# A change to a kernel

A Trainium2 kernel in Tile for eight cores. Each change is traced through the code before it is run; then its result is given, and at the end why.

## The inputs

From the reference program:

~~~python
kernel_name = 'mk_adj_resnorm_d4_adj_r2_c8d3b8'
~~~

The reference program's inputs, by name, type and shape, before any split over the cores:

~~~text
x: bfloat16 [8192, 64]
adj: bfloat16 [8192, 8192]
L0_gnn_W: bfloat16 [64, 64]
L1_gnn_t: bfloat16 [1]
L2_gnn_W_weight: bfloat16 [64, 64]
L2_gnn_W_bias: bfloat16 [64]
L3_gnn_W_gat: bfloat16 [64, 64]
L3_gnn_a_gat: bfloat16 [128, 1]
L3_gnn_w_ih_e: bfloat16 [192, 128]
L3_gnn_w_hh_e: bfloat16 [192, 64]
L3_gnn_b_ih_e: bfloat16 [192]
L3_gnn_b_hh_e: bfloat16 [192]
L3_gnn_w_ih_n: bfloat16 [192, 64]
L3_gnn_w_hh_n: bfloat16 [192, 64]
L3_gnn_b_ih_n: bfloat16 [192]
L3_gnn_b_hh_n: bfloat16 [192]
~~~

## The kernel

This version passes the check below.

~~~python
from concourse import mybir
import concourse.bass as bass
from concourse.masks import make_identity
bf = mybir.dt.bfloat16
f32 = mybir.dt.float32
ALU = mybir.AluOpType
ACTF = mybir.ActivationFunctionType
AX = mybir.AxisListType.X
EPS = 1e-5
FLOOR = 2.0 ** -63
NEG = -9000000000000000.0
GROUPS = [list(range(8))]
def input_shard_spec():
    return {
        "adj": (("core_a", "core_b", "hbm"), None),
        "x": (("core_a", "core_b", "hbm"), None),
    }
def kernel(tc, ins, outs):
    nc = tc.nc
    adj, x, out = ins["adj"], ins["x"], outs[0]
    V, S, P, T = nc.vector, nc.scalar, nc.gpsimd, nc.tensor
    adj_v = adj[:, :].rearrange("(p b) j -> b p j", b=8)
    from contextlib import ExitStack
    with ExitStack() as es:
        sb = es.enter_context(tc.sbuf_pool(name="sb", bufs=1))
        natp = es.enter_context(tc.sbuf_pool(name="natp", bufs=5))
        ps = es.enter_context(tc.psum_pool(name="ps", bufs=1))
        def bank(k, shape, dt, nm):
            return ps.tile(shape, dt, name=nm, offset=2048 * k)
        ptn = [0]
        def pt_tile(shape, dt, nm):
            ptn[0] += 1
            return bank(1 + ptn[0] % 5, shape, dt, nm)
        YG = [(b, b + 1) for b in range(8)]
        YS = [sb.tile([128, 8, 4, 64], bf, name=f"ys{h}", tag=f"e{h}") for h in range(2)]
        X2 = [sb.tile([128, 8, 4, 64], bf, name=f"x2a{h}", tag=f"x2a{h}") for h in range(2)]
        ccm = (tc.collective(
            replica_groups=GROUPS,
            shared_outs=[t[:] for t in YS + X2],
            sems=len(YG) + 3))
        cc = ccm.__enter__()
        sems = list(cc.sems)
        def bcast(dst, src, pat="R p b f -> S p R b f"):
            s = sems.pop(0)
            inc = cc.remote_dma_broadcast_einops(dst, src, remote_sem=s, repeat=pat)
            cc.wait_inc(s, inc, acquire=[dst])
        S.preload_act_table_set("natural_log_exp_and_others")
        ET = mybir.EngineType
        ms = tc.manual_schedule(engines={ET.PE, ET.DVE, ET.Activation, ET.SP, ET.Pool})
        ms.__enter__()
        xs = sb.tile([128, 8, 64], bf, name="xs", tag="xs")
        S.dma_start(out=xs[:], in_=x[:, :].rearrange("(p b) d -> p b d", b=8))
        w0 = sb.tile([64, 64], bf, name="w0")
        S.dma_start(out=w0[:], in_=ins["L0_gnn_W"][:, :])
        w2 = sb.tile([64, 64], bf, name="w2")
        w2a = sb.tile([65, 64], bf, name="w2a")
        wg = sb.tile([64, 64], bf, name="wg")
        av = sb.tile([64, 2], bf, name="av")
        wie = sb.tile([96, 2, 128], bf, name="wie")
        whh = sb.tile([96, 3, 2, 64], bf, name="whh")
        bb = sb.tile([1, 4, 192], bf, name="bb")
        dgb = sb.tile([128, 8], bf, name="dgb")
        pid = nc.sync.partition_id()
        dv = adj[:, bass.ds(pid * 1024, 1024)]
        dv = bass.AP(tensor=dv.tensor, offset=dv.offset, ap=[[8 * 8193, 128], [8193, 8]], runtime_checks=dv.runtime_checks)
        small = [(wie[:], ins["L3_gnn_w_ih_e"][:, :].rearrange("(s p) k -> p s k", p=96))]
        for k, nm in enumerate(["L3_gnn_w_hh_e", "L3_gnn_w_hh_n", "L3_gnn_w_ih_n"]):
            small.append((whh[:, k, :, :], ins[nm][:, :].rearrange("(s p) k -> p s k", p=96)))
        small += [(wg[:], ins["L3_gnn_W_gat"][:, :]),
                  (w2[:], ins["L2_gnn_W_weight"][:, :]),
                  (w2a[64:65, :], ins["L2_gnn_W_bias"][:].rearrange("(o n) -> o n", o=1)),
                  (av[:], ins["L3_gnn_a_gat"][:, 0].rearrange("(s d) -> d s", d=64))]
        for k, nm in enumerate(["L3_gnn_b_ih_e", "L3_gnn_b_hh_e", "L3_gnn_b_ih_n", "L3_gnn_b_hh_n"]):
            small.append((bb[:, k, :], ins[nm][:].rearrange("(o n) -> o n", o=1)))
        small.append((dgb[:], dv))
        nat = []
        for n in range(32):
            b, q = n // 4, n % 4
            t = natp.tile([128, 2048], bf, name="nat", tag="nat")
            nat.append(t)
            if n == 31:
                nc.sync.dma_start(out=t[:, 0:1024], in_=adj_v[b][:, 6144:7168])
                nc.sync.dma_start(out=t[:, 1024:2048], in_=adj_v[b][:, 7168:8192])
            else:
                nc.sync.dma_start(out=t[:], in_=adj_v[b][:, q * 2048:(q + 1) * 2048])
            if 3 <= n < 3 + len(small):
                nc.sync.dma_start(out=small[n - 3][0], in_=small[n - 3][1])
        ident = sb.tile([128, 128], bf, name="ident")
        make_identity(nc, ident[:])
        zero = sb.tile([128, 512], bf, name="zero", tag="zero")
        V.memset(zero[:], 0.0)
        cst = sb.tile([128, 4], f32, name="cst")
        V.memset(cst[:, 0:1], EPS * EPS / 0.81)
        V.memset(cst[:, 1:2], EPS)
        wsum = sb.tile([64, 2], f32, name="wsum")
        w0c = sb.tile([64, 64], bf, name="w0c")
        xm = sb.tile([128, 8], f32, name="xm")
        xc = sb.tile([128, 8, 64], f32, name="xc", tag="xc")
        xT = sb.tile([66, 1024], bf, name="xT", tag="xT")
        y = sb.tile([128, 8, 64], f32, name="y", tag="y")
        w2s = sb.tile([128, 64], bf, name="w2s")
        GB = [(0, 2), (2, 4), (4, 8)]
        Zg = [bank([0, 6, 7][g], [128, b1 - b0, 64], f32, f"Z{g}") for g, (b0, b1) in enumerate(GB)]
        Z = [Zg[g][:, b - b0, :] for g, (b0, b1) in enumerate(GB) for b in range(b0, b1)]
        def prep_x():
            ptx = pt_tile([64, 1024], bf, "ptx")
            for b in range(8):
                T.transpose(ptx[:, b * 128:(b + 1) * 128], xs[:, b, :], ident[:])
            V.reduce_sum(wsum[:, 0:1], w0[:], axis=AX)
            V.tensor_scalar(wsum[:, 1:2], wsum[:, 0:1], -1.0 / 64, None, ALU.mult)
            V.tensor_scalar(w0c[:], w0[:], wsum[:, 1:2], None, ALU.add)
            S.copy(xT[0:64, :], ptx[:])
        def prep_y():
            pty = pt_tile([128, 8, 64], f32, "pty")
            for b in range(8):
                T.matmul(pty[:, b, :], xT[0:64, b * 128:(b + 1) * 128], w0c[:], start=True, stop=True)
            S.copy(y[:], pty[:])
        def prep_xc():
            V.reduce_sum(xm[:], xs[:], axis=AX)
            V.tensor_scalar(xm[:], xm[:], -1.0 / 64, None, ALU.mult)
            V.tensor_tensor(xc[:], xs[:], xm[:].unsqueeze(2).to_broadcast([128, 8, 64]), ALU.add)
        def prep_z():
            for g, (b0, b1) in enumerate(GB):
                T.matmul(Zg[g][:].rearrange("p b d -> p (b d)"), ident[:], zero[:, 0:64 * (b1 - b0)], start=True,
                         stop=False, skip_group_check=True)
        def prep_w2():
            ptw = pt_tile([128, 64], bf, "ptw")
            T.transpose(ptw[0:64, :], w2[:], ident[0:64, 0:64])
            T.transpose(ptw[64:128, :], w2[:], ident[0:64, 0:64])
            S.copy(w2s[:], ptw[:])
            S.copy(w2a[0:64, :], ptw[0:64, :])
        NA, NB = 256, 194
        wp = sb.tile([96, 2, 64], bf, name="wp")
        wl = sb.tile([96, 2], f32, name="wl")
        wA = sb.tile([128, NA], bf, name="wA")
        wB = sb.tile([128, NB], bf, name="wB")
        wAn = sb.tile([128, NA], bf, name="wAn")
        wBn = sb.tile([128, NB], bf, name="wBn")
        hA = sb.tile([65, NA], bf, name="hA")
        hB = sb.tile([65, 256], bf, name="hB")
        wgT = sb.tile([64, 64], bf, name="wgT")
        whT = sb.tile([64, 3, 192], bf, name="whT")
        ga = sb.tile([1, 66], f32, name="ga")
        gb = sb.tile([1, 64], bf, name="gb")
        br = sb.tile([1, 2, 256], bf, name="br")
        bs = sb.tile([1, 2, 64], f32, name="bs")
        dia = sb.tile([128, 8], f32, name="dia")
        dpos = sb.tile([128, 8], f32, name="dpos")
        dplus = sb.tile([128, 8], f32, name="dplus")
        hd = sb.tile([128, 8], f32, name="hd")
        d1 = sb.tile([128, 8], f32, name="d1")
        mhalf = sb.tile([128, 8], f32, name="mhalf")
        def w_a():
            for t in (wp, wA, wB, hA, hB, ga, gb):
                P.memset(t[:], 0.0)
            P.memset(mhalf[:], -0.5)
        def w_a2():
            P.tensor_scalar(wl[:], wie[:, :, 63], -1.0, None, ALU.mult)
            for s in range(2):
                P.tensor_scalar(wp[:, s, 1:64], wie[:, s, 0:63], wl[:, s:s + 1], None, ALU.add)
        def w_b():
            ptp = pt_tile([64, 192], bf, "ptp")
            for s in range(2):
                T.transpose(ptp[:, s * 96:(s + 1) * 96], wp[:, s, :], ident[0:96, 0:96])
            S.copy(wA[0:64, 0:192], ptp[:])
        def w_c():
            ptg = pt_tile([64, 64], bf, "ptg")
            T.transpose(ptg[:], wg[:], ident[0:64, 0:64])
            S.copy(wgT[:], ptg[:])
        def w_d():
            pth = pt_tile([64, 3, 192], bf, "pth")
            for k in range(3):
                for s in range(2):
                    T.transpose(pth[:, k, s * 96:(s + 1) * 96], whh[:, k, s, :], ident[0:96, 0:96])
            S.copy(whT[:], pth[:])
        def w_e():
            ptA = pt_tile([64, 192], f32, "ptA")
            T.matmul(ptA[:], wgT[:], whT[:, 2, :], start=True, stop=True)
            S.copy(wB[64:128, 0:192], ptA[:])
        def w_f():
            ptB = pt_tile([1, 64], f32, "ptB")
            T.matmul(ptB[:], av[:, 0:1], wgT[:], start=True, stop=True)
            S.copy(ga[:, 1:65], ptB[:])
            P.tensor_scalar(ga[:, 65:66], ga[:, 64:65], -1.0, None, ALU.mult)
            P.tensor_scalar(gb[:, 1:64], ga[:, 1:64], ga[:, 65:66], None, ALU.add)
        def w_g():
            ptC = pt_tile([64, 2], f32, "ptC")
            T.matmul(ptC[:, 0:1], gb[:], ident[0:1, 0:1], start=True, stop=True)
            S.copy(wB[0:64, 192:193], ptC[:, 0:1])
            P.memset(wB[0:1, 193:194], 1.0)
        def w_h():
            P.tensor_scalar(wAn[:], wA[:], -1.0, None, ALU.mult)
            P.tensor_scalar(wBn[:], wB[:], -1.0, None, ALU.mult)
        def w_i(k):
            t = (hA, hB)[k]
            P.tensor_copy(t[0:64, 0:128], whT[:, k, 0:128])
            P.tensor_scalar(t[0:64, 128:192], whT[:, k, 128:192], 0.5, None, ALU.mult)
            P.tensor_copy(t[0:64, 192:256], t[0:64, 128:192])
        def w_j(k):
            P.tensor_tensor(br[:, k, 0:128], bb[:, 2 * k, 0:128], bb[:, 2 * k + 1, 0:128], ALU.add)
            P.tensor_scalar(bs[:, k, :], bb[:, 2 * k + 1, 128:192], 0.5, None, ALU.mult)
            P.tensor_copy(br[:, k, 192:256], bs[:, k, :])
            P.tensor_tensor(br[:, k, 128:192], bs[:, k, :], bb[:, 2 * k, 128:192], ALU.add)
        def w_k():
            P.tensor_copy(dia[:], dgb[:])
            P.tensor_scalar(dpos[:], dia[:], 0.0, None, ALU.is_gt)
            P.tensor_scalar(dplus[:], dia[:], 0.0, None, ALU.max)
            P.tensor_scalar(hd[:], dia[:], 0.5, None, ALU.mult)
            P.tensor_scalar(d1[:], dia[:], 1.0, None, ALU.add)
        def w_x():
            P.memset(xT[64:65, :], 1.0)
        prep = {27: w_x, 0: w_a, 7: w_a2, 9: w_b, 10: prep_w2, 11: w_c, 12: w_d, 13: w_e, 14: w_f, 15: lambda: w_i(0),
                16: w_g, 17: lambda: w_i(1), 19: lambda: w_j(0), 21: lambda: w_j(1), 23: w_h, 25: w_k}
        AT = [sb.tile([128, 8, 8, 128], bf, name=f"at{R}") for R in range(8)]
        mins = sb.tile([128, 64], f32, name="mins")
        dacc = sb.tile([128, 8, 8], f32, name="dacc")
        V.memset(dacc[:], 0.0)
        deg = sb.tile([128, 8], f32, name="deg")
        dinv = sb.tile([128, 8], f32, name="dinv")
        lnd = sb.tile([128, 8], f32, name="lnd")
        yso = sb.tile([128, 8, 64], bf, name="yso", tag="yso")
        def l0_unit(ib, jb):
            for R in range(8):
                T.matmul(Z[ib], AT[R][:, ib, jb, :], YS[jb // 4][:, R, jb % 4, :],
                         start=False, stop=False, skip_group_check=True)
        units = {}
        for ib in range(8):
            for jb in range(8):
                units[ib, jb] = max(4 * ib + 4, 4 * jb + 10)
        def emit_units(n, k, test=lambda ib, jb: True):
            av_ = sorted((ib // 2 if ib < 4 else 2, units[ib, jb], ib, jb) for ib, jb in units if units[ib, jb] <= n and test(ib, jb))
            for _, _, ib, jb in av_[:k]:
                l0_unit(ib, jb)
                del units[ib, jb]
        def deg_a(b):
            V.reduce_sum(deg[:, b:b + 1], dacc[:, b, :], axis=AX)
            V.tensor_scalar(lnd[:, b:b + 1], deg[:, b:b + 1], 1.0, FLOOR, ALU.add, ALU.max)
            S.activation(lnd[:, b:b + 1], lnd[:, b:b + 1], ACTF.Ln)
            S.activation(dinv[:, b:b + 1], lnd[:, b:b + 1], ACTF.Exp, scale=-0.5)
        def deg_b(b):
            V.scalar_tensor_tensor(dinv[:, b:b + 1], deg[:, b:b + 1], -1.0, dinv[:, b:b + 1], ALU.is_gt, ALU.mult)
            V.tensor_scalar(yso[:, b, :], y[:, b, :], dinv[:, b:b + 1], None, ALU.mult)
            bcast(YS[b // 4][:, :, b % 4:b % 4 + 1, :], yso[:, b:b + 1, :])
        dve_sum = {1, 9, 17, 25}
        pool_sum = {2, 4, 6, 8, 10, 12, 14, 16, 18, 20, 22, 24, 26, 29}
        def trans(n, r2):
            b, q = n // 4, n % 4
            t, R = nat[n], q * 2 + r2
            pt = pt_tile([128, 1024], bf, "pt")
            for k in range(8):
                T.transpose(pt[:, k * 128:(k + 1) * 128], t[:, r2 * 1024 + k:(r2 + 1) * 1024:8], ident[:])
            def evac():
                V.tensor_scalar(AT[R][:, b, :, :].rearrange("p k i -> p (k i)"), pt[:], 0.0, None,
                                ALU.add, ALU.min, accum_out=mins[:, b * 8 + R:b * 8 + R + 1])
            return evac
        def dsum(eng, n, lo, hi, slot):
            b, q = n // 4, n % 4
            o = dacc[:, b, slot:slot + 1]
            if eng is S:
                jk = sb.tile([128, 2048], bf, name="jka", tag="G1a", bufs=1)
                S.activation(jk[:, lo:hi], nat[n][:, lo:hi], ACTF.Copy, accum_out=o)
            else:
                jk = sb.tile([128, hi - lo if eng is P else 2048], bf, name="jkv", tag="jkv" if eng is V else "HTs", bufs=1)
                eng.tensor_scalar(jk[:, 0:hi - lo], nat[n][:, lo:hi], 1.0, None, ALU.mult, ALU.add, accum_out=o)
        def psum_(n):
            b, q = n // 4, n % 4
            pa = sb.tile([128, 1024], f32, name="padd", tag="usq", bufs=1)
            P.tensor_tensor(pa[:], nat[n][:, 0:1024], nat[n][:, 1024:2048], ALU.add)
            def fin():
                jk = sb.tile([128, 2048], bf, name="jka", tag="G1a", bufs=1)
                S.activation(jk[:, 0:1024], pa[:], ACTF.Copy, accum_out=dacc[:, b, q:q + 1])
            return fin
        for n in range(31):
            b, q = n // 4, n % 4
            if n == 0:
                prep_x()
            if n in prep:
                prep[n]()
            fin = psum_(n) if n in pool_sum else None
            ev = [trans(n, 0), trans(n, 1)]
            if n == 0:
                prep_z()
            if n == 1:
                prep_y()
            ev[0]()
            if q == 0 and b:
                deg_a(b - 1)
            if n == 30:
                dsum(S, n, 0, 1024, 3)
            elif fin:
                fin()
            elif n not in dve_sum:
                dsum(S, n, 0, 2048, q)
            if n == 30:
                dsum(V, n, 1024, 2048, 2)
            ev[1]()
            if q == 0 and b:
                deg_b(b - 1)
            if n in dve_sum:
                dsum(V, n, 0, 2048, q)
            if n == 2:
                prep_xc()
            emit_units(n, 2 if n < 20 else 3)
        dsum(V, 31, 0, 1024, 4)
        ev = [trans(31, 0), trans(31, 1)]
        dsum(S, 31, 1024, 1536, 5)
        dsum(V, 31, 1536, 2048, 6)
        deg_a(7)
        ev[0]()
        deg_b(7)
        ev[1]()
        for k in range(2):
            nc.sync.dma_start(out=(hA, hB)[k][64:65, :], in_=br[:, k, :])
        emit_units(99, 99, lambda ib, jb: ib < 4 and jb < 7)
        emit_units(99, 8, lambda ib, jb: jb < 7)
        x2f = sb.tile([128, 8, 64], f32, name="x2f", tag="x2f")
        x2b = sb.tile([128, 8, 64], bf, name="x2b", tag="xs")
        usq = sb.tile([128, 16, 64], f32, name="usq", tag="usq")
        u, sq = usq[:, 0:8, :], usq[:, 8:16, :]
        st = sb.tile([128, 16, 8], f32, name="st")
        def bg(ap, b0, b1):
            return ap[:, b0:b1].unsqueeze(2).to_broadcast([128, b1 - b0, 64])
        def bc(ap, h):
            return bg(ap, 4 * h, 4 * h + 4)
        for g, (b0, b1) in enumerate(GB):
            emit_units(99, 99, lambda ib, jb: b0 <= ib < b1)
            bl, gs = range(b0, b1), slice(b0, b1)
            for b in bl:
                T.matmul(Z[b], ident[:], yso[:, b, :], start=False, stop=(b == b1 - 1), skip_group_check=True)
            for b in bl:
                V.scalar_tensor_tensor(u[:, b, :], Z[b], dinv[:, b:b + 1], xc[:, b, :], ALU.mult, ALU.add)
            for b in bl:
                V.scalar_tensor_tensor(sq[:, b, :], u[:, b, :], 1.0, u[:, b, :], ALU.mult, ALU.mult,
                                       accum_out=st[:, 0, b:b + 1])
            S.activation(st[:, 1, gs], st[:, 0, gs], ACTF.Ln, scale=(0.81 + EPS) / (64 * 0.81), bias=cst[:, 0:1])
            S.activation(st[:, 2, gs], st[:, 1, gs], ACTF.Exp, scale=-0.5)
            V.tensor_tensor(x2b[:, gs, :], u[:, gs, :], bg(st[:, 2, :], b0, b1), ALU.mult)
            bcast(X2[b0 // 4][:, :, b0 % 4:b0 % 4 + b1 - b0, :], x2b[:, gs, :])
            P.tensor_tensor(x2f[:, gs, :], u[:, gs, :], bg(st[:, 2, :], b0, b1), ALU.mult)
        def new_exchange(outs_, n):
            nonlocal ccm, cc
            ccm.__exit__(None, None, None)
            ccm = tc.collective(replica_groups=GROUPS, shared_outs=[t[:] for t in outs_], sems=n)
            cc = ccm.__enter__()
            sems.extend(cc.sems)
        X3 = [sb.tile([128, 8, 4, 66], bf, name=f"x3a{h}", tag=f"e{h}") for h in range(2)]
        new_exchange(X3, 3)
        HT = [bank(2 + h, [128, 512], f32, f"HT{h}") for h in range(2)]
        HTs = sb.tile([128, 1024], bf, name="HTs", tag="HTs")
        H = [bank([1, 4][h], [128, 4, 64], f32, f"H{h}") for h in range(2)]
        x3b = sb.tile([128, 8, 66], bf, name="x3b")
        x3f = sb.tile([128, 8, 64], f32, name="x3f", tag="xc")
        P.memset(x3b[:, :, 0:1], 1.0)
        P.memset(x3b[:, :, 65:66], 0.0)
        r = sb.tile([128, 8, 64], f32, name="r", tag="y")
        bst = sb.tile([128, 8, 6], f32, name="bst")
        bmv = sb.tile([128, 8, 2], f32, name="bmv")
        def own_T(src, b0, b1, bk):
            pt = bank(bk, [64, 128 * (b1 - b0)], bf, "pto")
            for b in range(b0, b1):
                T.transpose(pt[:, (b - b0) * 128:(b - b0 + 1) * 128], src(b), ident[:])
            S.copy(xT[0:64, b0 * 128:b1 * 128], pt[:])
        order = [(R, jb) for b0, b1 in GB for R in range(8) for jb in range(b0, b1)]
        def l2_tiles(h, lo, hi):
            for n in range(lo, hi):
                R, jb = order[n]
                par = (jb % 2) * 64
                T.matmul(HT[h][par:par + 64, :], X2[jb // 4][:, R, jb % 4, :], AT[R][:, 4 * h:4 * h + 4, jb, :],
                         start=(n < 2), stop=(n >= 62))
        def l2_evac(b0, b1):
            S.copy(HTs[:, b0 * 128:b1 * 128], HT[b0 // 4][:, (b0 % 4) * 128:(b0 % 4 + b1 - b0) * 128])
        def l2_out(b0, b1):
            for b in range(b0, b1):
                o = H[b // 4][:, b % 4, :]
                T.matmul(o, xT[0:65, b * 128:(b + 1) * 128], w2a[:], start=True, stop=False)
                T.matmul(o, HTs[:, b * 128:(b + 1) * 128], w2s[:], start=False, stop=True)
        def l2_epi(b0, b1):
            hs, bl = slice(b0, b1), range(b0, b1)
            S.activation(r[:, hs, :], H[b0 // 4][:, b0 % 4:b0 % 4 + b1 - b0, :], ACTF.Relu)
            for b in bl:
                V.scalar_tensor_tensor(sq[:, b, :], r[:, b, :], 1.0, r[:, b, :], ALU.mult, ALU.mult,
                                       accum_out=st[:, 3, b:b + 1])
            V.tensor_scalar(st[:, 3, hs], st[:, 3, hs], FLOOR, None, ALU.max)
            S.activation(st[:, 4, hs], st[:, 3, hs], ACTF.Ln)
            S.activation(st[:, 5, hs], st[:, 4, hs], ACTF.Exp, scale=0.5)
            yield
            V.tensor_scalar(st[:, 5, hs], st[:, 5, hs], 1e-7, None, ALU.add)
            V.reciprocal(st[:, 6, hs], st[:, 5, hs])
            for b in bl:
                V.scalar_tensor_tensor(u[:, b, :], r[:, b, :], st[:, 6, b:b + 1], x2f[:, b, :], ALU.mult, ALU.add)
            for b in bl:
                V.bn_stats(bst[:, b, :], u[:, b, :])
            for b in bl:
                V.bn_aggr(bmv[:, b, :], bst[:, b, :])
            S.activation(st[:, 9, hs], bmv[:, hs, 1], ACTF.Ln, bias=cst[:, 1:2])
            S.activation(st[:, 10, hs], st[:, 9, hs], ACTF.Exp, scale=-0.5)
            yield
            for b in bl:
                V.tensor_scalar(x3b[:, b, 1:65], u[:, b, :], bmv[:, b, 0:1], st[:, 10, b:b + 1], ALU.subtract, ALU.mult)
            bcast(X3[b0 // 4][:, :, b0 % 4:b0 % 4 + b1 - b0, :], x3b[:, hs, :])
            P.tensor_tensor(x3d[:, hs, 0:64], x3b[:, hs, 0:64], bg(dpos, b0, b1), ALU.mult)
            P.tensor_tensor(x3d[:, hs, 64:128], x3b[:, hs, 1:65], bg(dplus, b0, b1), ALU.mult)
            P.tensor_tensor(u[:, hs, :], u[:, hs, :], bg(bmv[:, :, 0], b0, b1), ALU.subtract)
            P.tensor_tensor(x3f[:, hs, :], u[:, hs, :], bg(st[:, 10, :], b0, b1), ALU.mult)
            yield
        chunks = [(0, 4, 4, 0, 2, 4), (4, 3, 4, 1, 2, 4), (7, 1, 8, 0, 1, 7)]
        SA = [bank(c[3], [128, c[1], 128], f32, f"SA{k}") for k, c in enumerate(chunks)]
        tiles = []
        for ci, (b0, nb, nj, _, _, _) in enumerate(chunks):
            for jb in range(0, 8, nj):
                for R in range(8):
                    tiles.append((ci, R, jb, R == 0 and jb == 0, R == 7 and jb + nj == 8))
        NT = len(tiles)
        masks = {}
        def mk(i):
            if i >= NT:
                return
            ci, R, jb = tiles[i][:3]
            b0, nb, nj = chunks[ci][:3]
            m = masks[i] = natp.tile([128, nb, nj, 128], bf, name="msk", tag="nat")
            a = AT[R][:, b0:b0 + nb, jb:jb + nj, :]
            if i in act_masks:
                S.sign(m[:], a)
            else:
                V.tensor_scalar(m[:], a, 0.0, None, ALU.is_gt)
        def tl(i, lo=0, hi=None):
            ci, R, jb, f, l = tiles[i]
            b0, nb, nj = chunks[ci][:3]
            m = masks[i]
            for k in range(lo, nj if hi is None else hi):
                Xt = X3[(jb + k) // 4]
                first, last = f and k == 0, l and k == nj - 1
                T.matmul(SA[ci][0:64, :, :], Xt[:, R, (jb + k) % 4, 0:64], m[:, :, k, :], start=first, stop=last)
                T.matmul(SA[ci][64:128, :, :], Xt[:, R, (jb + k) % 4, 1:65], AT[R][:, b0:b0 + nb, jb + k, :],
                         start=first, stop=last)
        act_masks = {7, 11, 15, 18, 21, 24, 27, 30}
        x2s = lambda b: x2b[:, b, :]
        x3s = lambda b: x3b[:, b, 1:65]
        x3d = sb.tile([128, 8, 128], bf, name="x3d", tag="G1b")
        x3dT = sb.tile([128, 1024], bf, name="x3dT", tag="jkv")
        def run(g, k=99):
            for _ in range(k):
                if next(g, 1) == 1:
                    return
        own_T(x2s, 0, 2, 5)
        l2_tiles(0, 0, 8)
        own_T(x2s, 2, 4, 5)
        l2_tiles(0, 8, 32)
        own_T(x2s, 4, 8, 5)
        l2_tiles(0, 32, 64)
        for i in range(5):
            mk(i)
        l2_evac(0, 2)
        l2_tiles(1, 0, 4)
        l2_out(0, 2)
        l2_evac(2, 4)
        e = [l2_epi(0, 2), l2_epi(2, 4)]
        run(e[0], 1)
        l2_tiles(1, 4, 6)
        l2_out(2, 4)
        run(e[1], 1)
        run(e[0], 1)
        run(e[1], 1)
        run(e[0])
        run(e[1])
        l2_tiles(1, 6, 64)
        l2_evac(4, 8)
        tl(0, 0, 2)
        tl(1, 0, 2)
        l2_out(4, 8)
        e = l2_epi(4, 8)
        run(e, 1)
        for i in range(2, 5):
            tl(i, 0, 2)
        def own_T3(b0, b1):
            own_T(x3s, b0, b1, 5)
            ptd = bank(6, [128, 128 * (b1 - b0)], bf, "ptd")
            for b in range(b0, b1):
                T.transpose(ptd[:, (b - b0) * 128:(b - b0 + 1) * 128], x3d[:, b, :], ident[:])
            S.copy(x3dT[:, 128 * b0:128 * b1], ptd[:])
        OG = [sb.tile([128, 8, 4, 64], bf, name=f"oga{h}", tag=f"x2a{h}") for h in range(2)]
        trs = [sb.tile([128, 8, 128], bf, name=f"trs{k}", tag=["x2f", "trs1"][k]) for k in range(2)]
        ob = sb.tile([128, 8, 64], bf, name="ob", tag="yso")
        SAs = sb.tile([128, 1024], bf, name="SAs", tag="HTs")
        hx1 = sb.tile([128, 8, 64], f32, name="hx1", tag="y")
        G, W = {}, {}
        def l3_gates_x(ci):
            b0, nb, nj, bk, bkA, bkB = chunks[ci]
            G[ci] = bank(bkA, [128, nb, 256], f32, "gA"), bank(bkB, [128, nb, 512], f32, "gB")
            gA, gB = G[ci]
            for k in range(nb):
                bsl = slice((b0 + k) * 128, (b0 + k + 1) * 128)
                T.matmul(gB[:, k, 194:450], xT[0:65, bsl], hB[:], start=True, stop=True)
            W[ci] = sb.tile([128, 328 * nb], f32, name="G1", tag=["G1a", "G1a", "G1b"][ci])
            gi = W[ci][:, 0:192 * nb].rearrange("p (a b) -> p a b", a=nb)
            S.copy(gi, gB[:, :, 194:386])
        def l3_evac(ci):
            b0, nb = chunks[ci][:2]
            f = V.tensor_copy if ci == 2 else S.copy
            f(SAs[:, b0 * 128:(b0 + nb) * 128], SA[ci][:])
        def l3_gates(ci):
            b0, nb, nj, bk, bkA, bkB = chunks[ci]
            gA, gB = G[ci]
            for k in range(nb):
                bsl = slice((b0 + k) * 128, (b0 + k + 1) * 128)
                T.matmul(gB[:, k, 0:194], x3dT[:, bsl], wBn[:], start=True, stop=False)
                T.matmul(gB[:, k, 0:194], SAs[:, bsl], wB[:], start=False, stop=True)
            for k in range(nb):
                bsl = slice((b0 + k) * 128, (b0 + k + 1) * 128)
                T.matmul(gA[:, k, :], xT[0:65, bsl], hA[:], start=True, stop=False)
                T.matmul(gA[:, k, :], x3dT[:, bsl], wAn[:], start=False, stop=False)
                T.matmul(gA[:, k, :], SAs[:, bsl], wA[:], start=False, stop=True)
        def l3_epi(ci):
            b0, nb, nj, bk, bkA, bkB = chunks[ci]
            gA, gB = G[ci]
            cs = slice(b0, b0 + nb)
            fin = ci == 2
            go = [192 * nb]
            G1 = W[ci]
            def wt(n):
                go[0] += nb * n
                assert go[0] <= 328 * nb
                return G1[:, go[0] - nb * n:go[0]].rearrange("p (a b) -> p a b", a=nb)
            gi = G1[:, 0:192 * nb].rearrange("p (a b) -> p a b", a=nb)
            tre = trs[0][:, cs, :]
            trn = trs[1][:, cs, :]
            ne = u[:, cs, :]
            nn = sq[:, cs, :]
            hx = x3f[:, cs, :]
            ec, E, cn = wt(2), wt(2), wt(1)
            e, de, dn = wt(1), wt(64), gi[:, :, 0:64]
            V.tensor_copy(ec, gB[:, :, 192:194])
            V.scalar_tensor_tensor(e, ec[:, :, 0:1], 0.2, ec[:, :, 0:1], ALU.mult, ALU.max)
            V.tensor_scalar(E[:, :, 0:1], e, -NEG, 0.0, ALU.add, ALU.min)
            V.tensor_scalar(E[:, :, 1:2], e, -NEG, 0.0, ALU.add, ALU.max)
            S.activation(E[:, :, 0:1], E[:, :, 0:1], ACTF.Exp)
            S.activation(E[:, :, 1:2], E[:, :, 1:2], ACTF.Exp, scale=-1.0)
            S.activation(tre, gA[:, :, 0:128], ACTF.Tanh, scale=0.5)
            V.tensor_scalar(cn, ec[:, :, 1:2], -1.0, 8192.0, ALU.mult, ALU.add)
            V.tensor_scalar(ec[:, :, 1:2], ec[:, :, 1:2], 0.5, None, ALU.max)
            yield
            V.tensor_tensor(e, ec[:, :, 1:2], E[:, :, 0:1], ALU.mult)
            V.tensor_tensor(cn, cn, E[:, :, 1:2], ALU.mult)
            V.tensor_tensor(e, e, cn, ALU.add)
            V.reciprocal(e, e)
            V.tensor_tensor(e, e, E[:, :, 0:1], ALU.mult)
            for k in range(nb):
                V.scalar_tensor_tensor(gi[:, k, :], gB[:, k, 0:192], e[:, k, :], gi[:, k, :], ALU.mult, ALU.add)
            S.activation(trn, gi[:, :, 0:128], ACTF.Tanh, scale=0.5)
            yield
            V.tensor_tensor(ne, tre[:, :, 0:64], gA[:, :, 192:256], ALU.mult)
            V.tensor_tensor(ne, ne, gA[:, :, 128:192], ALU.add)
            S.activation(ne, ne, ACTF.Tanh)
            yield
            V.tensor_tensor(nn, trn[:, :, 0:64], gB[:, :, 386:450], ALU.mult)
            V.tensor_tensor(nn, nn, gi[:, :, 128:192], ALU.add)
            S.activation(nn, nn, ACTF.Tanh)
            P.tensor_tensor(de, hx, ne, ALU.subtract)
            P.tensor_tensor(de, de, tre[:, :, 64:128], ALU.mult)
            P.tensor_tensor(de, de, ne, ALU.add)
            yield
            V.tensor_tensor(dn, hx, nn, ALU.subtract)
            V.tensor_tensor(dn, dn, trn[:, :, 64:128], ALU.mult)
            yield
            V.tensor_tensor(dn, dn, nn, ALU.add)
            V.tensor_tensor(dn, dn, de, ALU.add)
            yield
            for k in range(nb):
                V.scalar_tensor_tensor(dn[:, k, :], dn[:, k, :], hd[:, b0 + k:b0 + k + 1], hx1[:, b0 + k, :], ALU.mult, ALU.add)
            for k in range(nb):
                V.bn_stats(bst[:, b0 + k, :], dn[:, k, :])
            for k in range(nb):
                V.bn_aggr(bmv[:, b0 + k, :], bst[:, b0 + k, :])
            s1 = st[:, 11, cs]
            if fin:
                S.activation(s1, bmv[:, cs, 1], ACTF.Ln, bias=cst[:, 1:2])
                S.activation(s1, s1, ACTF.Exp, scale=-0.5)
            else:
                V.tensor_scalar(s1, bmv[:, cs, 1], EPS, None, ALU.add)
                P.tensor_tensor(s1, s1, mhalf[:, 0:nb], ALU.pow)
            yield
            for k in range(nb):
                V.tensor_scalar(ob[:, b0 + k, :], dn[:, k, :], bmv[:, b0 + k, 0:1], st[:, 11, b0 + k:b0 + k + 1],
                                ALU.subtract, ALU.mult)
            b = b0
            while b < b0 + nb:
                be = min(b0 + nb, (b // 4 + 1) * 4)
                og = OG[b // 4][:, :, b % 4:b % 4 + be - b, :]
                bcast(og, ob[:, b:be, :])
                nc.sync.dma_start(out=out[:, :].rearrange("(r p b) d -> p r b d", r=8, p=128)[:, :, b:be, :], in_=og)
                b = be
            yield
        for i in range(NT):
            if i < 5:
                tl(i, 2)
            else:
                tl(i)
            mk(i + 5)
            if i < 5:
                run(e, 1)
            if i == 1:
                own_T3(0, 4)
                P.tensor_tensor(hx1[:, 0:4, :], x3f[:, 0:4, :], bc(d1, 0), ALU.mult)
            if i == 8:
                own_T3(4, 8)
                P.tensor_tensor(hx1[:, 4:8, :], x3f[:, 4:8, :], bc(d1, 1), ALU.mult)
                new_exchange(OG, 3)
            if i == 12:
                l3_gates_x(0)
            if i == 15:
                l3_evac(0)
                e0 = l3_epi(0)
            if i == 16:
                l3_gates(0)
            if 16 <= i < 31:
                run(e0, 1)
            if i == 29:
                l3_gates_x(1)
            if i == 31:
                l3_evac(1)
                e1 = l3_epi(1)
            if i == 32:
                l3_gates(1)
            if i == 35:
                l3_gates_x(2)
            if 33 <= i < 39:
                run(e1, 1)
        l3_evac(2)
        l3_gates(2)
        e2 = l3_epi(2)
        for _ in range(12):
            run(e2, 1)
            run(e1, 1)
        ms.__exit__(None, None, None)
        ccm.__exit__(None, None, None)
~~~

## The check

Each version is built for the chip and then run in the instruction-level simulator with its race detector on. The run must end, and the outputs must be finite and agree with the reference within bounds. A version can fail by a data race, a semaphore race, a deadlock, NaN or inf, wrong values, a read of memory that it has not written, or a refusal by the build. The simulator fills memory that was never written with NaN and refuses most reads of bytes that still belong to an earlier tile. Tile gives a tile its slot at its first write; tiles of one tag take their slots in the order in which the code first writes them, while other ready work may be reordered; a deadlock over slots is found when the kernel is built. The race detector takes semaphore waits and drains, with what follows from them, as order. Queue order serves between TensorE's matmuls and transposes, except in the row-tile case below; on another engine it does not order a compute instruction's write after an earlier compute instruction's read, whatever the distance. It also counts as data races, when nothing orders them, two engines on one PSUM bank and 32-partition quadrant, reads included; two matmuls from different row tiles of one tiling mode into one bank and quadrant; and two Pool instructions in which different Q7 cores both read or both write the same 16 partitions, the cores being counted from each operand's start partition. A wait on an engine's compute instruction covers its earlier compute instructions. Most reads of SBUF or PSUM bytes last written under another tensor's name are refused, padding included.

## Change 1, to the kernel above

~~~diff
--- before.py
+++ after.py
@@ -181,14 +181,15 @@
             ptB = pt_tile([1, 64], f32, "ptB")
             T.matmul(ptB[:], av[:, 0:1], wgT[:], start=True, stop=True)
             S.copy(ga[:, 1:65], ptB[:])
+        def w_f2():
             P.tensor_scalar(ga[:, 65:66], ga[:, 64:65], -1.0, None, ALU.mult)
             P.tensor_scalar(gb[:, 1:64], ga[:, 1:64], ga[:, 65:66], None, ALU.add)
         def w_g():
             ptC = pt_tile([64, 2], f32, "ptC")
             T.matmul(ptC[:, 0:1], gb[:], ident[0:1, 0:1], start=True, stop=True)
             S.copy(wB[0:64, 192:193], ptC[:, 0:1])
+        def w_h():
             P.memset(wB[0:1, 193:194], 1.0)
-        def w_h():
             P.tensor_scalar(wAn[:], wA[:], -1.0, None, ALU.mult)
             P.tensor_scalar(wBn[:], wB[:], -1.0, None, ALU.mult)
         def w_i(k):
@@ -209,8 +210,8 @@
             P.tensor_scalar(d1[:], dia[:], 1.0, None, ALU.add)
         def w_x():
             P.memset(xT[64:65, :], 1.0)
-        prep = {27: w_x, 0: w_a, 7: w_a2, 9: w_b, 10: prep_w2, 11: w_c, 12: w_d, 13: w_e, 14: w_f, 15: lambda: w_i(0),
-                16: w_g, 17: lambda: w_i(1), 19: lambda: w_j(0), 21: lambda: w_j(1), 23: w_h, 25: w_k}
+        prep = {0: w_a, 9: w_a2, 12: w_b, 10: prep_w2, 11: w_c, 13: w_d, 14: w_e, 15: w_f, 17: lambda: w_i(0),
+                18: w_f2, 19: lambda: w_i(1), 20: w_g, 21: lambda: w_j(0), 23: lambda: w_j(1), 25: w_h, 27: w_k, 28: w_x}
         AT = [sb.tile([128, 8, 8, 128], bf, name=f"at{R}") for R in range(8)]
         mins = sb.tile([128, 64], f32, name="mins")
         dacc = sb.tile([128, 8, 8], f32, name="dacc")
@@ -403,37 +404,42 @@
             P.tensor_tensor(u[:, hs, :], u[:, hs, :], bg(bmv[:, :, 0], b0, b1), ALU.subtract)
             P.tensor_tensor(x3f[:, hs, :], u[:, hs, :], bg(st[:, 10, :], b0, b1), ALU.mult)
             yield
-        chunks = [(0, 4, 4, 0, 2, 4), (4, 3, 4, 1, 2, 4), (7, 1, 8, 0, 1, 7)]
-        SA = [bank(c[3], [128, c[1], 128], f32, f"SA{k}") for k, c in enumerate(chunks)]
-        tiles = []
-        for ci, (b0, nb, nj, _, _, _) in enumerate(chunks):
+        chunks = [(0, 4, 1, 4, 0, 2, 4), (4, 2, 1, 8, 1, 2, 4), (6, 1, 2, 8, 0, 3, 6), (7, 1, 2, 8, 1, 0, 7)]
+        NC = len(chunks)
+        SA = [bank(c[4], [128, c[1], 128], f32, f"SA{k}") for k, c in enumerate(chunks)]
+        tiles, start = [], []
+        for ci, (b0, nb, nr, nj) in enumerate(c[:4] for c in chunks):
+            start.append(len(tiles))
             for jb in range(0, 8, nj):
-                for R in range(8):
-                    tiles.append((ci, R, jb, R == 0 and jb == 0, R == 7 and jb + nj == 8))
+                for R in range(0, 8, nr):
+                    tiles.append((ci, R, jb, R == 0 and jb == 0, R + nr == 8 and jb + nj == 8))
         NT = len(tiles)
         masks = {}
         def mk(i):
             if i >= NT:
                 return
-            ci, R, jb = tiles[i][:3]
-            b0, nb, nj = chunks[ci][:3]
-            m = masks[i] = natp.tile([128, nb, nj, 128], bf, name="msk", tag="nat")
-            a = AT[R][:, b0:b0 + nb, jb:jb + nj, :]
-            if i in act_masks:
-                S.sign(m[:], a)
-            else:
-                V.tensor_scalar(m[:], a, 0.0, None, ALU.is_gt)
+            ci, R0, jb = tiles[i][:3]
+            b0, nb, nr, nj = chunks[ci][:4]
+            m = masks[i] = natp.tile([128, nr, nb, nj, 128], bf, name="msk", tag="nat")
+            for r2 in range(nr):
+                a = AT[R0 + r2][:, b0:b0 + nb, jb:jb + nj, :]
+                if i in act_masks:
+                    S.sign(m[:, r2], a)
+                else:
+                    V.tensor_scalar(m[:, r2], a, 0.0, None, ALU.is_gt)
         def tl(i, lo=0, hi=None):
-            ci, R, jb, f, l = tiles[i]
-            b0, nb, nj = chunks[ci][:3]
+            ci, R0, jb, f, l = tiles[i]
+            b0, nb, nr, nj = chunks[ci][:4]
             m = masks[i]
-            for k in range(lo, nj if hi is None else hi):
-                Xt = X3[(jb + k) // 4]
-                first, last = f and k == 0, l and k == nj - 1
-                T.matmul(SA[ci][0:64, :, :], Xt[:, R, (jb + k) % 4, 0:64], m[:, :, k, :], start=first, stop=last)
-                T.matmul(SA[ci][64:128, :, :], Xt[:, R, (jb + k) % 4, 1:65], AT[R][:, b0:b0 + nb, jb + k, :],
-                         start=first, stop=last)
-        act_masks = {7, 11, 15, 18, 21, 24, 27, 30}
+            for r2 in range(nr):
+                R = R0 + r2
+                for k in range(lo, nj if hi is None else hi):
+                    Xt = X3[(jb + k) // 4]
+                    first, last = f and r2 == 0 and k == 0, l and r2 == nr - 1 and k == nj - 1
+                    T.matmul(SA[ci][0:64, :, :], Xt[:, R, (jb + k) % 4, 0:64], m[:, r2, :, k, :], start=first, stop=last)
+                    T.matmul(SA[ci][64:128, :, :], Xt[:, R, (jb + k) % 4, 1:65], AT[R][:, b0:b0 + nb, jb + k, :],
+                             start=first, stop=last)
+        act_masks = {18, 20, 22}
         x2s = lambda b: x2b[:, b, :]
         x3s = lambda b: x3b[:, b, 1:65]
         x3d = sb.tile([128, 8, 128], bf, name="x3d", tag="G1b")
@@ -485,36 +491,48 @@
         hx1 = sb.tile([128, 8, 64], f32, name="hx1", tag="y")
         G, W = {}, {}
         def l3_gates_x(ci):
-            b0, nb, nj, bk, bkA, bkB = chunks[ci]
+            b0, nb, nr, nj, bk, bkA, bkB = chunks[ci]
             G[ci] = bank(bkA, [128, nb, 256], f32, "gA"), bank(bkB, [128, nb, 512], f32, "gB")
             gA, gB = G[ci]
             for k in range(nb):
                 bsl = slice((b0 + k) * 128, (b0 + k + 1) * 128)
                 T.matmul(gB[:, k, 194:450], xT[0:65, bsl], hB[:], start=True, stop=True)
-            W[ci] = sb.tile([128, 328 * nb], f32, name="G1", tag=["G1a", "G1a", "G1b"][ci])
+            if nb > 1:
+                W[ci] = sb.tile([128, 328 * nb], f32, name="G1", tag=["G1a", "G1b"][ci])
+            else:
+                W[ci] = natp.tile([128, 1024], f32, name="G1", tag="nat")
             gi = W[ci][:, 0:192 * nb].rearrange("p (a b) -> p a b", a=nb)
             S.copy(gi, gB[:, :, 194:386])
+            if nb == 1:
+                T.matmul(gB[:, 0, 0:194], x3dT[:, bsl], wBn[:], start=True, stop=False)
+                T.matmul(gA[:, 0, :], xT[0:65, bsl], hA[:], start=True, stop=False)
+                T.matmul(gA[:, 0, :], x3dT[:, bsl], wAn[:], start=False, stop=False)
         def l3_evac(ci):
             b0, nb = chunks[ci][:2]
-            f = V.tensor_copy if ci == 2 else S.copy
+            f = V.tensor_copy if nb == 1 else S.copy
             f(SAs[:, b0 * 128:(b0 + nb) * 128], SA[ci][:])
         def l3_gates(ci):
-            b0, nb, nj, bk, bkA, bkB = chunks[ci]
+            b0, nb = chunks[ci][:2]
             gA, gB = G[ci]
             for k in range(nb):
                 bsl = slice((b0 + k) * 128, (b0 + k + 1) * 128)
-                T.matmul(gB[:, k, 0:194], x3dT[:, bsl], wBn[:], start=True, stop=False)
+                if nb > 1:
+                    T.matmul(gB[:, k, 0:194], x3dT[:, bsl], wBn[:], start=True, stop=False)
                 T.matmul(gB[:, k, 0:194], SAs[:, bsl], wB[:], start=False, stop=True)
             for k in range(nb):
                 bsl = slice((b0 + k) * 128, (b0 + k + 1) * 128)
-                T.matmul(gA[:, k, :], xT[0:65, bsl], hA[:], start=True, stop=False)
-                T.matmul(gA[:, k, :], x3dT[:, bsl], wAn[:], start=False, stop=False)
+                if nb > 1:
+                    T.matmul(gA[:, k, :], xT[0:65, bsl], hA[:], start=True, stop=False)
+                    T.matmul(gA[:, k, :], x3dT[:, bsl], wAn[:], start=False, stop=False)
                 T.matmul(gA[:, k, :], SAs[:, bsl], wA[:], start=False, stop=True)
+        def l3_out(b0, nb):
+            og = OG[b0 // 4][:, :, b0 % 4:b0 % 4 + nb, :]
+            bcast(og, ob[:, b0:b0 + nb, :])
+            nc.sync.dma_start(out=out[:, :].rearrange("(r p b) d -> p r b d", r=8, p=128)[:, :, b0:b0 + nb, :], in_=og)
         def l3_epi(ci):
-            b0, nb, nj, bk, bkA, bkB = chunks[ci]
+            b0, nb = chunks[ci][:2]
             gA, gB = G[ci]
             cs = slice(b0, b0 + nb)
-            fin = ci == 2
             go = [192 * nb]
             G1 = W[ci]
             def wt(n):
@@ -551,85 +569,130 @@
             V.tensor_tensor(ne, tre[:, :, 0:64], gA[:, :, 192:256], ALU.mult)
             V.tensor_tensor(ne, ne, gA[:, :, 128:192], ALU.add)
             S.activation(ne, ne, ACTF.Tanh)
+            P.tensor_tensor(de, hx, ne, ALU.subtract)
+            P.tensor_tensor(de, de, tre[:, :, 64:128], ALU.mult)
+            P.tensor_tensor(de, de, ne, ALU.add)
             yield
             V.tensor_tensor(nn, trn[:, :, 0:64], gB[:, :, 386:450], ALU.mult)
             V.tensor_tensor(nn, nn, gi[:, :, 128:192], ALU.add)
             S.activation(nn, nn, ACTF.Tanh)
-            P.tensor_tensor(de, hx, ne, ALU.subtract)
-            P.tensor_tensor(de, de, tre[:, :, 64:128], ALU.mult)
-            P.tensor_tensor(de, de, ne, ALU.add)
-            yield
-            V.tensor_tensor(dn, hx, nn, ALU.subtract)
-            V.tensor_tensor(dn, dn, trn[:, :, 64:128], ALU.mult)
-            yield
-            V.tensor_tensor(dn, dn, nn, ALU.add)
-            V.tensor_tensor(dn, dn, de, ALU.add)
-            yield
-            for k in range(nb):
-                V.scalar_tensor_tensor(dn[:, k, :], dn[:, k, :], hd[:, b0 + k:b0 + k + 1], hx1[:, b0 + k, :], ALU.mult, ALU.add)
+            P.tensor_tensor(dn, hx, nn, ALU.subtract)
+            P.tensor_tensor(dn, dn, trn[:, :, 64:128], ALU.mult)
+            P.tensor_tensor(dn, dn, nn, ALU.add)
+            P.tensor_tensor(dn, dn, de, ALU.add)
+            P.tensor_tensor(dn, dn, bg(hd, b0, b0 + nb), ALU.mult)
+            P.tensor_tensor(dn, dn, hx1[:, cs, :], ALU.add)
+            yield
             for k in range(nb):
                 V.bn_stats(bst[:, b0 + k, :], dn[:, k, :])
             for k in range(nb):
                 V.bn_aggr(bmv[:, b0 + k, :], bst[:, b0 + k, :])
             s1 = st[:, 11, cs]
-            if fin:
-                S.activation(s1, bmv[:, cs, 1], ACTF.Ln, bias=cst[:, 1:2])
-                S.activation(s1, s1, ACTF.Exp, scale=-0.5)
-            else:
-                V.tensor_scalar(s1, bmv[:, cs, 1], EPS, None, ALU.add)
-                P.tensor_tensor(s1, s1, mhalf[:, 0:nb], ALU.pow)
+            V.tensor_scalar(s1, bmv[:, cs, 1], EPS, None, ALU.add)
+            P.tensor_tensor(s1, s1, mhalf[:, 0:nb], ALU.pow)
             yield
             for k in range(nb):
                 V.tensor_scalar(ob[:, b0 + k, :], dn[:, k, :], bmv[:, b0 + k, 0:1], st[:, 11, b0 + k:b0 + k + 1],
                                 ALU.subtract, ALU.mult)
-            b = b0
-            while b < b0 + nb:
-                be = min(b0 + nb, (b // 4 + 1) * 4)
-                og = OG[b // 4][:, :, b % 4:b % 4 + be - b, :]
-                bcast(og, ob[:, b:be, :])
-                nc.sync.dma_start(out=out[:, :].rearrange("(r p b) d -> p r b d", r=8, p=128)[:, :, b:be, :], in_=og)
-                b = be
-            yield
+            l3_out(b0, nb)
+            yield
+        def l3_epi1(ci):
+            b = chunks[ci][0]
+            gA, gB = G[ci]
+            last = ci == NC - 1
+            G1 = W[ci]
+            gi, de, A1, B1, sc = G1[:, 0:192], G1[:, 192:256], G1[:, 256:320], G1[:, 320:384], G1[:, 384:392]
+            GE, dn = G1[:, 392:520], gi[:, 0:64]
+            tre, trn, ne, nn, hx = trs[0][:, b, :], trs[1][:, b, :], u[:, b, :], sq[:, b, :], x3f[:, b, :]
+            e, E0, E1, c1, c2, den = (sc[:, k:k + 1] for k in range(6))
+            ct = sc[:, 6:8]
+            hdb = hd[:, b:b + 1]
+            V.tensor_copy(ct, gB[:, 0, 192:194])
+            V.scalar_tensor_tensor(e, ct[:, 0:1], 0.2, ct[:, 0:1], ALU.mult, ALU.max)
+            V.tensor_scalar(E0, e, -NEG, 0.0, ALU.add, ALU.min)
+            V.tensor_scalar(E1, e, -NEG, 0.0, ALU.add, ALU.max)
+            V.tensor_scalar(c2, ct[:, 1:2], -1.0, 8192.0, ALU.mult, ALU.add)
+            V.tensor_scalar(c1, ct[:, 1:2], 0.5, None, ALU.max)
+            S.activation(E0, E0, ACTF.Exp)
+            S.activation(E1, E1, ACTF.Exp, scale=-1.0)
+            S.activation(tre, gA[:, 0, 0:128], ACTF.Tanh, scale=0.5)
+            V.tensor_tensor(c1, c1, E0, ALU.mult)
+            V.scalar_tensor_tensor(den, E1, c2, c1, ALU.mult, ALU.add)
+            yield
+            V.tensor_tensor(ne, tre[:, 0:64], gA[:, 0, 192:256], ALU.mult)
+            V.reciprocal(den, den)
+            V.tensor_tensor(ne, ne, gA[:, 0, 128:192], ALU.add)
+            V.tensor_tensor(den, den, E0, ALU.mult)
+            S.activation(ne, ne, ACTF.Tanh)
+            V.scalar_tensor_tensor(gi, gB[:, 0, 0:192], den, gi, ALU.mult, ALU.add)
+            S.activation(trn, gi[:, 0:128], ACTF.Tanh, scale=0.5)
+            yield
+            P.tensor_tensor(de, hx, ne, ALU.subtract)
+            P.tensor_tensor(de, de, tre[:, 64:128], ALU.mult)
+            P.tensor_tensor(de, de, ne, ALU.add)
+            V.tensor_tensor(nn, trn[:, 0:64], gB[:, 0, 386:450], ALU.mult)
+            V.tensor_tensor(B1, trn[:, 64:128], hx, ALU.mult)
+            V.tensor_tensor(nn, nn, gi[:, 128:192], ALU.add)
+            S.activation(nn, nn, ACTF.Tanh)
+            if last:
+                S.preload_act_table_set("natural_log_exp_and_others")
+            yield
+            V.tensor_scalar(A1, trn[:, 64:128], -1.0, hdb, ALU.mult, ALU.mult)
+            V.tensor_scalar(A1, A1, hdb, None, ALU.add)
+            V.tensor_tensor(B1, B1, de, ALU.add)
+            V.scalar_tensor_tensor(B1, B1, hdb, hx1[:, b, :], ALU.mult, ALU.add)
+            yield
+            V.tensor_tensor(dn, nn, A1, ALU.mult)
+            V.tensor_tensor(dn, dn, B1, ALU.add)
+            V.bn_stats(bst[:, b, :], dn)
+            V.bn_aggr(bmv[:, b, :], bst[:, b, :])
+            s1 = st[:, 11, b:b + 1]
+            if last:
+                S.activation(s1, bmv[:, b, 1:2], ACTF.Ln, bias=cst[:, 1:2])
+                S.activation(s1, s1, ACTF.Exp, scale=-0.5)
+            else:
+                V.tensor_scalar(s1, bmv[:, b, 1:2], EPS, None, ALU.add)
+                P.tensor_tensor(s1, s1, mhalf[:, 0:1], ALU.pow)
+            yield
+            V.tensor_scalar(ob[:, b, :], dn, bmv[:, b, 0:1], s1, ALU.subtract, ALU.mult)
+            l3_out(b, 1)
+            yield
+        steps = {}
+        def at(i, *fs):
+            steps.setdefault(i, []).extend(fs)
+        ep = {}
+        def st_(ci, k=1):
+            def f():
+                if ci not in ep:
+                    ep[ci] = (l3_epi if chunks[ci][1] > 1 else l3_epi1)(ci)
+                run(ep[ci], k)
+            return f
+        def hx1_(h):
+            P.tensor_tensor(hx1[:, 4 * h:4 * h + 4, :], x3f[:, 4 * h:4 * h + 4, :], bc(d1, h), ALU.mult)
+        for i in range(5):
+            at(i, lambda: run(e, 1))
+        at(1, lambda: own_T3(0, 4), lambda: hx1_(0))
+        at(8, lambda: own_T3(4, 8), lambda: hx1_(1), lambda: new_exchange(OG, 4))
+        at(12, lambda: l3_gates_x(0))
+        at(15, lambda: l3_evac(0))
+        at(16, lambda: l3_gates(0))
+        for i in range(17, 21):
+            at(i, st_(0))
+        at(23, lambda: l3_evac(1))
+        at(24, st_(0), lambda: l3_gates_x(1), lambda: l3_gates(1), st_(1))
+        at(25, st_(1), st_(0))
+        at(26, st_(1))
+        at(27, st_(1), lambda: l3_gates_x(2), lambda: l3_evac(2))
+        at(28, lambda: l3_gates(2), st_(2))
+        at(29, st_(2), st_(1))
+        at(30, st_(2), st_(1), lambda: l3_gates_x(3))
+        at(31, st_(2), lambda: l3_evac(3), lambda: l3_gates(3), st_(2), st_(3), st_(2), st_(3), st_(2))
         for i in range(NT):
-            if i < 5:
-                tl(i, 2)
-            else:
-                tl(i)
+            tl(i, 2 if i < 5 else 0)
             mk(i + 5)
-            if i < 5:
-                run(e, 1)
-            if i == 1:
-                own_T3(0, 4)
-                P.tensor_tensor(hx1[:, 0:4, :], x3f[:, 0:4, :], bc(d1, 0), ALU.mult)
-            if i == 8:
-                own_T3(4, 8)
-                P.tensor_tensor(hx1[:, 4:8, :], x3f[:, 4:8, :], bc(d1, 1), ALU.mult)
-                new_exchange(OG, 3)
-            if i == 12:
-                l3_gates_x(0)
-            if i == 15:
-                l3_evac(0)
-                e0 = l3_epi(0)
-            if i == 16:
-                l3_gates(0)
-            if 16 <= i < 31:
-                run(e0, 1)
-            if i == 29:
-                l3_gates_x(1)
-            if i == 31:
-                l3_evac(1)
-                e1 = l3_epi(1)
-            if i == 32:
-                l3_gates(1)
-            if i == 35:
-                l3_gates_x(2)
-            if 33 <= i < 39:
-                run(e1, 1)
-        l3_evac(2)
-        l3_gates(2)
-        e2 = l3_epi(2)
+            for f in steps.get(i, []):
+                f()
         for _ in range(12):
-            run(e2, 1)
-            run(e1, 1)
+            st_(3)()
         ms.__exit__(None, None, None)
         ccm.__exit__(None, None, None)
~~~

### Trace

1. Hunks, in order.
   - Weight prep: `w_f` is split into `w_f` and `w_f2`; the `wB[0:1, 193:194]` memset moves from `w_g` to `w_h`; the `prep` table is renumbered.
   - Chunks: four instead of three, with a new `nr` field; masks become `[128, nr, nb, nj, 128]` in `natp` tag "nat"; new `act_masks`; new bank numbers.
   - `l3_gates_x`: `W` for `nb == 1` comes from "nat", for chunk 1 from "G1b"; three matmuls are pulled forward for `nb == 1`.
   - `l3_out` is factored out. `l3_epi` moves the `dn` work to Pool. `l3_epi1` is new.
   - The final loop is driven by the `steps` table; `new_exchange(OG, 4)`.

2. Prep order. Small load k is issued at n = 3+k: wie 3, whh 4-6, wg 7, w2 8, av 10, bb 11-14, dgb 15. The uses are `w_a2` 9, `prep_w2` 10, `w_c` 11, `w_d` 13, `w_f` 15, `w_j` 21 and 23, `w_k` 27. All come after their loads. In the chain, `w_b` (12) follows `w_a2` (9), `w_e` (14) follows `w_c` and `w_d`, `w_i(0)` (17) follows `w_d`, `w_f2` (18) follows `w_f`, `w_g` (20) follows `w_f2`, and `w_h` (25) follows `w_b`, `w_e` and `w_g`. Each trip has at most one prep PSUM tile beside the two `pt` tiles, on five rotating banks, and each is evacuated in program order.

3. Is the moved `wB` memset seen by `wBn`? `P.memset(wB[0:1, 193:194], 1.0)` stands directly before the Pool read of `wB[:]`. Both operands start at partition 0, so core 0 writes and core 0 reads that row. `w_a` zeroed the rest.

4. Tile counts. Chunk 0 gives 2·8 = 16 tiles (0-15), chunk 1 gives 8 (16-23), chunk 2 gives 4 (24-27), chunk 3 gives 4 (28-31). NT = 32. Mask elements are 4·4·128, 2·8·128 and 2·1·8·128: 2048 bf16 each, or 4096 bytes, exactly the slot. Each `r2` half is written in full.
   Start flags: `f and r2 == 0 and k == 0` fires once per chunk and column half. The last one needs `R + nr == 8`, so tile 27 (R0 = 6, r2 = 1, k = 7) closes chunk 2. Tiles 0-4 have nr = 1, and their early `tl(i, 0, 2)` joins the later `tl(i, 2)` without a gap.

5. Do the two `W` tiles in "nat" starve the five slots? At i = 26, `mk(31)` is the last mask. At i = 27, after `tl(27)`, masks 28-31 hold four slots. `W[2]` is first written by `S.copy(gi, ...)` and takes mask 27's slot, whose reader is already issued. At i = 30, `W[3]` takes mask 28's slot, already read by `tl(28)`. No release depends on a later instruction. The size 1024 fp32 is 4096 bytes, and the highest column named is 520.

6. PSUM banks. `gA[0]` is banks 2-3, `gB[0]` banks 4-7, `gA[1]` 2, `gB[1]` 4-5, `gA[2]` 3, `gB[2]` 6, `gA[3]` 0, `gB[3]` 7. SA tiles: banks 0, 1, 0, 1.
   `SA[0]` is evacuated at 15 and `SA[2]` is first written at 24. `SA[1]` is evacuated at 23 and `SA[3]` written at 28. `SA[2]` is evacuated at 27 and `gA[3]` written at 30. The last `gB[0]` read is in the fourth stage of `l3_epi(0)`, run at i = 20; `gB[1]` begins at 24. None overlap alive.

7. Do the early matmuls break accumulation? In `gB` of a single-block chunk, columns 194:450 finish with stop, then `gB[:, 0, 0:194]` starts in the same bank. By the Trainium skill's PSUM page, `first_mm` clears bits, not data, so the finished columns survive. The group on 0:194 then closes in `l3_gates` with start=False, and nothing else starts in that bank meanwhile. `gA` opens and stays open alone in bank 3 or 0. The ScalarE read of 194:386 precedes the PE write into that bank; the dependency tracking at bank level separates the two engines.

8. Stage counts. `l3_epi` has six stages; chunk 0 runs at 17, 18, 19, 20, 24, 25, and chunk 1 at 24, 25, 26, 27, 29, 30. `l3_epi1(2)` runs at 28, 29, 30, then four times at 31: six stages plus an empty call. `l3_epi1(3)` gets two at 31 and the rest from the closing twelve. All four `l3_out` calls happen, four semaphores for four broadcasts. The first exchange used 11 and the second 3, so `sems` is empty at i = 8. The X3 broadcast of `l2_epi(4, 8)` is issued at i = 1, where `run(e, 1)` was appended before `own_T3`.

9. Does `lambda: run(e, 1)` bind the wrong `e`? The `e` in both epilogues is local to them; the kernel's `e` stays `l2_epi(4, 8)`.

10. Algebra of `l3_epi1`, with t for `trn[:, 64:128]`. A1 = hd − hd·t. B1 = hd·(t·hx + de) + hx1. Then nn·A1 + B1 = hd·((hx − nn)·t + nn + de) + hx1, the old value. `den` = E1·c2 + E0·c1, inverted and multiplied by E0, also agrees. In `l3_epi` the Pool chain has the old order with `bg(hd, ...)` broadcast.

11. Operands. Each VectorE op with a `gA` or `gB` input has only that one PSUM tensor. Pool reads `hx`, `ne`, `nn`, `tre`, `trn`, `hd`, `hx1`, all SBUF. In `W[2]`, `gi` is written by the copy; `ct`, `e`, E0, E1, c1, c2, `den`, A1, B1 and `de` are each written before being read; `GE` is never touched. `dn` overwrites `gi[:, 0:64]` after `trn` has read it.
    `S.preload_act_table_set` comes after the last Tanh; Ln and Exp follow in that set.

12. Space. "G1b" grows from 2048 (`x3d`) to 656·4 = 2624 bytes. `x3d` is last read at i = 8 and `W[1]` is written at 24. Sum in bytes per partition: AT 131072, nat 20480, e0/e1 8448, x2a 8192, xs 1024, loads and constants 4704, x group 6464, weights 6400, six small 192, degree group with `yso` 1632, G1a 5248, jkv 4096, HTs 2048, usq 4096, x2f 2048, st 512, x3b 1056, bst and bmv 256, trs1 2048, G1b 2624. The total is 212640, against about 208 KiB. It fits by a few hundred bytes at most; what the builder reserves besides is not printed.

13. Weighing. No fault was found. The riskiest new access is `W[2]` and `W[3]` in the mask slots, closed by `if i >= NT: return`, which stops new masks from i = 27. The thin SBUF margin is the main residual risk. The forecast is that the version passes.

Verdict before the run: it passes the check (chance of passing: 82 in 100).

### Result

The version passed the check.

## Why change 1 passed

A near version deadlocked:

~~~text
concourse.bass_interp.DeadlockException: Deadlock detected!
Tile G1_2448 (needed by I-2449, InstTensorCopy from kernel.py::505) is waiting for a slot of tag 'G1a' of pool 'sb' (bufs=1); all of that tag's slots are held by G1_2162.
If the tiles on a line above must be live at the same time, raise bufs= for their tag or give some of them another tag.
Core 0, ins I-2450, InstMatmult from kernel.py::520 deadlocked waiting for instruction I-2449, InstTensorCopy from kernel.py::505 to complete in instruction I-2450
Core 0, ins I-2451, InstMatmult from kernel.py::521 deadlocked waiting for instruction I-2449, InstTensorCopy from kernel.py::505 to complete in instruction I-2451
[cut]
~~~

From that version to this one:

~~~diff
--- before.py
+++ after.py
@@ -499,5 +499,5 @@
                 T.matmul(gB[:, k, 194:450], xT[0:65, bsl], hB[:], start=True, stop=True)
             if nb > 1:
-                W[ci] = sb.tile([128, 328 * nb], f32, name="G1", tag="G1a")
+                W[ci] = sb.tile([128, 328 * nb], f32, name="G1", tag=["G1a", "G1b"][ci])
             else:
                 W[ci] = natp.tile([128, 1024], f32, name="G1", tag="nat")
@@ -682,6 +682,6 @@
         at(24, st_(0), lambda: l3_gates_x(1), lambda: l3_gates(1), st_(1))
         at(25, st_(1), st_(0))
-        at(26, st_(1), lambda: l3_gates_x(2))
-        at(27, st_(1), lambda: l3_evac(2))
+        at(26, st_(1))
+        at(27, st_(1), lambda: l3_gates_x(2), lambda: l3_evac(2))
         at(28, lambda: l3_gates(2), st_(2))
         at(29, st_(2), st_(1))
~~~

The easiest place to break is chunk 1's gate tile. At i = 24 the steps are `st_(0), lambda: l3_gates_x(1), lambda: l3_gates(1), st_(1)`, yet chunk 0's sixth stage, `V.tensor_scalar(ob[:, b0 + k, :], dn[:, k, :], ...`, runs only at i = 25. `dn` is part of `W[0]`, so `W[0]` is live when `W[1]` is first written.

`tag=["G1a", "G1b"][ci]` keeps them apart. The earlier G1b tile, `x3d`, is last read by `own_T3(4, 8)` at i = 8.

The near version gave both "G1a". Its message says `G1_2448` waits while `G1_2162` holds the only slot; these are `W[1]` and `W[0]`, the only tiles named G1 that the near version gives that tag. The waiting copy fits `S.copy(gi, gB[:, :, 194:386])`; the two matmuls behind it fit `l3_gates(1)`, which writes the same `gB` banks. Chunk 1's `V.tensor_copy(ec, ...)` needs those results and stands ahead of chunk 0's `ob` read on VectorE, so the slot is never freed.

The second hunk matters likewise, not run alone. At i = 26 masks 27 to 31 hold all five "nat" slots; `W[2]` there would wait for `tl(27)`, queued on TensorE behind a matmul needing `W[2]`'s copy. At i = 27 that read is already issued.

The deciding rule comes from the message: a tile waits until its tag's slot is released.

On a chip. No chip run of this version is shown, and a pass in the simulator leaves that open.

The trace in hindsight. The forecast was right, but the trace reached it without closing the most exposed wait. Step 5 did the equivalent work for "nat": four masks left after `tl(27)`, and `W[3]` in mask 28's slot. Step 8 recounts chunk 0's stages at 24 and 25 against chunk 1's start at 24, and step 12 notes that `x3d` is last read at 8 before `W[1]` at 24; the trace did not join these to ask whether `W[0]` still held "G1a". Step 3 has one slip without consequence: the `wB` memset does not stand directly before the read of `wB[:]`, since `P.tensor_scalar(wAn[:], wA[:], ...` comes between them. The SBUF total recounts to 212640 bytes, and the result settles step 12's doubt about the thin margin, since the build accepted the version.

To carry over. When a software-pipelined epilogue is rescheduled so that two chunks overlap, check for each bufs=1 tag that the earlier tile's last reader is issued before anything on its engine that needs the next tile of that tag.
